# A change to a kernel

A Trainium2 kernel in raw Bass. Each change is traced through the code before it is run; then its result is given, and at the end why.

## The inputs

The reference program's inputs, by name, type and shape:

~~~text
x: float32 [2, 2048, 512]
condB_tauraws: float32 [2]
cond_256: float32 [2, 128]
condB_bn2: float32 [2]
cond_1024: float32 [2, 512]
itok_B_0_30: int32 [2]
itok_B_0_8: int32 [2]
itok_B_0_7: int32 [2]
L0_cond_tau_ctx: float32 []
L0_cond_Wg: float32 [512, 1024]
L0_cond_bg: float32 [512]
L0_cond_Wn1: float32 [128, 512]
L0_cond_bn1: float32 [128]
L0_cond_Wsoma: float32 [512, 512]
L0_cond_bsoma: float32 [512]
L0_cond_Wtemp: float32 [512, 512]
L0_cond_btemp: float32 [512]
L0_cond_Wout: float32 [512, 512]
L0_cond_gamma: float32 [512]
L0_cond_beta: float32 [512]
L1_cond_W: float32 [32, 512, 512]
L1_cond_b: float32 [32, 512]
L2_cond_W1: float32 [10, 512, 128]
L2_cond_b1: float32 [10, 128]
L2_cond_W2: float32 [10, 128, 512]
L2_cond_b2: float32 [10, 512]
L2_cond_gamma: float32 [10, 512]
L2_cond_beta: float32 [10, 512]
L3_cond_weight: float32 [8, 512, 512]
L3_cond_bias: float32 [8, 512]
~~~

## The kernel

This version passes the check below. Parts that the changes do not touch are left out, as marked.

~~~python
from contextlib import ExitStack
import concourse.bass as bass
from concourse import mybir
P = 128
BLK = 512
ALU = mybir.AluOpType
ACT = mybir.ActivationFunctionType
# ... lines 8 to 13 stand in the diff
        engine.wait_ge(semaphore, count)
def residual_chain_kernel(nc: bass.Bass, t: dict, out: bass.AP):
    B, SEQ, E = t["x"].shape
    NC = E // P
    NBLK = B * SEQ // BLK
    PER_SEQ = SEQ // BLK
    TILES = BLK // P
    D = t["condB_tauraws"].shape[0]
    H = t["L0_cond_Wn1"].shape[0]
    A = t["L2_cond_W1"].shape[2]
# ... lines 24 to 29 stand in the diff
    mod_rows = nc.dram_tensor("mod_scratch", (D, BLK), F32, kind="Internal").ap()
    with ExitStack() as ctx:
        def sb(name, shape, dt=F32):
            return ctx.enter_context(nc.sbuf_tensor(name, shape, dt))
        def sem(name):
            return ctx.enter_context(nc.semaphore(name))
# ... lines 36 to 40 left out
        wn2_h, wn2_l = sb("wn2_h", [P, D], F32R), sb("wn2_l", [P, D], F32R)
        x_tok = sb("x_tok", [P, 2, E])
# ... lines 43 to 49 stand in the diff
        soma = sb("soma", [P, NC, BLK])
        gate = sb("gate", [P, 2, BLK])
        t_h, t_l = sb("t_h", [P, NC, BLK], F32R), sb("t_l", [P, NC, BLK], F32R)
        s_h, s_l = sb("s_h", [P, NC, BLK], F32R), sb("s_l", [P, NC, BLK], F32R)
# ... lines 54 to 65 left out
        w_blend = sb("w_blend", [P, D, NC])
        taus = sb("taus", [P, 1 + D])
# ... lines 68 to 73 stand in the diff
        nbias = sb("nbias", [P, TILES])
        newton = sb("newton", [P, 3, TILES])
        const = sb("const", [P, 4, TILES])
        l2names = ["b1", "lb1", "b2", "gamma2", "beta2", "b1b2", "beta_b2"]
        seq = {n: sb("seq_" + n, [P, B, NC]) for n in l2names}
        idx = sb("idx", [1, 8], I32)
        pt = [ctx.enter_context(nc.psum_tensor(f"pt{i}", [P, 512], F32)) for i in range(2)]
        pc = [ctx.enter_context(nc.psum_tensor(f"pc{i}", [P, 512], F32)) for i in range(2)]
        pm = [ctx.enter_context(nc.psum_tensor(f"pm{i}", [P, 512], F32)) for i in range(4)]
        u_bank = [pt[1], pc[0], pc[1], pt[1]]
# ... lines 84 to 89 stand in the diff
        small_in, wide_in = sem("small_in"), sem("wide_in")
        weight_in = [sem(f"weight_in{n}") for n in range(6)]
        idx_in = sem("idx_in")
        l1_in = [[sem(f"l1_in{b}{half}") for half in range(2)] for b in range(B)]
        l2_in, l3_in = ([sem(f"{n}{b}") for b in range(B)] for n in ("l2_in", "l3_in"))
        lw_in, b3_in = sem("lw_in"), sem("b3_in")
        yn_in, yx_in = sem("yn_in"), sem("yx_in")
        out_done = [sem(f"out_done{s}") for s in range(2)]
        setup_done, setup_v = sem("setup_done"), sem("setup_v")
        consts_v, consts_a = sem("consts_v"), sem("consts_a")
        w_turned, w_hi, w_lo = sem("w_turned"), sem("w_hi"), sem("w_lo")
        tx_done, h1_mm, u_mm, v_mm, mod_mm, soma_mm, wt_mm, wo_mm = (
            sem(n) for n in ("tx_done", "h1_mm", "u_mm", "v_mm", "mod_mm", "soma_mm", "wt_mm", "wo_mm"))
        xcopy, h1_gelu, h1_hi, soma_g, mod_raw, mod_t, z_t, temp_hi, gate_t, s_hi, ln_out = (
            sem(n) for n in ("xcopy", "h1_gelu", "h1_hi", "soma_g", "mod_raw", "mod_t", "z_t", "temp_hi",
                             "gate_t", "s_hi", "ln_out"))
# ... lines 106 to 113 stand in the diff
            sem(n) for n in ("y_hi", "x2_hi", "x2_all", "relu_done", "hid_hi", "n2_act", "n2_dve", "x3_hi"))
        (y_sum, y_lo, x2_lo, hid_lo, ln2_stats, ln2_mv, x3_sum, x3_lo, out_ready) = (
            sem(n) for n in ("y_sum", "y_lo", "x2_lo", "hid_lo", "ln2_stats", "ln2_mv", "x3_sum", "x3_lo",
                             "out_ready"))
        ln2_rstd, stats_seen = sem("ln2_rstd"), sem("stats_seen")
        l1_hi, l1_lo, l2_hi, l2_lo, l3_hi, l3_lo = (
            sem(n) for n in ("l1_hi", "l1_lo", "l2_hi", "l2_lo", "l3_hi", "l3_lo"))
        l1_eye, l3_eye, l3_turned, bias_done = (sem(n) for n in ("l1_eye", "l3_eye", "l3_turned", "bias_done"))
# ... lines 122 to 131 left out
        l1_raw = [x_t, stage_b]
        l2_raw = [mod[:, :, :], stage_b[:, 0:2, :]]
        l3_raw = stage_b[:, :, :]
        def adapter_parts(b):
# ... lines 136 to 146 stand in the diff
        def block_of(scratch, i):
            return scratch[bass.ds(i, 1)].rearrange("a p k e -> (a p) k e")
        L0W = [
            ("wn1", t["L0_cond_Wn1"].rearrange("(n p) c -> p n c", p=P), gate[:, 0:1, :]),
            ("wg_ctx", t["L0_cond_Wg"][:, E:2 * E].rearrange("(n p) c -> p n c", p=P), stage_a),
            ("wg_x", t["L0_cond_Wg"][:, 0:E].rearrange("(n p) c -> p n c", p=P), stage_b),
            ("wsoma", t["L0_cond_Wsoma"].rearrange("(n p) c -> p n c", p=P), soma),
# ... lines 154 to 162 left out
        def w_dest(n, k):
            if n == WN1:
                return (w[:, :, :].rearrange("p a b -> p (a b)") for w in (wn1_h, wn1_l))
            h, lo, at = [None, (wg_h, wg_l, NC), (wg_h, wg_l, 0), (ws_h, ws_l, 0), (wt_h, wt_l, 0),
# ... lines 167 to 174 left out
        def l3_bank(j, k):
            if isinstance(j, int) and j == NBLK - 2:
                return [pm[0], pm[1], pt[1], pt[0]][k]
            return [pm[0], pm[1], pm[2], pm[3] if last_block(j) else pt[0]][k]
        def x_first(j):
            return x_tok[:, j, :] if j < 2 else ctx_t[:, j - 2, :]
        @block.sync
        def _(sp):
            def load_weight(n):
                _, src, raw = L0W[n]
                if n == WTEMP:
                    sp.wait_ge(w_turned, W_BEFORE[WGC] + 4)
                if n == WOUT:
# ... lines 188 to 206 stand in the diff
                sp.dma_start(block_of(n_scratch, j), stage_a[:, :, :]).then_inc(n_out, 16)
            load_x(0, 0)
            load_x(0, 1)
            load_weight(WN1)
            load_x(0, 2)
            load_x(0, 3)
            load_weight(WGC)
            with nc.allow_non_contiguous_dma(reason="bias columns, a few hundred words"):
                sp.dma_start(col_bn1[:, :], t["L0_cond_bn1"].rearrange("(p k) -> p k", k=1)).then_inc(small_in, 16)
                for n, src in (("bsoma", "L0_cond_bsoma"), ("bg", "L0_cond_bg"), ("btemp", "L0_cond_btemp"),
                               ("gamma", "L0_cond_gamma"), ("beta", "L0_cond_beta")):
                    sp.dma_start(cols[n][:, :], t[src].rearrange("(k p) -> p k", p=P)).then_inc(small_in, 16)
                for d in range(D):
# ... lines 220 to 240 stand in the diff
                step(i)
            sp.wait_ge(idx_in, 48)
# ... lines 243 to 250 left out
            def cols_of(src, n):
                return src[bass.ds(n, 1), :].rearrange("a (k p) -> p (a k)", p=P)
            def load_l1_half(b, half):
                src = t["L1_cond_W"][bass.ds(cat(b), 1)].rearrange("a (k p) o -> p (a k) o", p=P)
# ... lines 255 to 265 left out
            def load_b3(b):
                sp.dma_start(mod[:, b, :], t["L3_cond_bias"][bass.ds(subj(b), 1), :].rearrange(
                    "a c -> (a c)").partition_broadcast(P)).then_inc(b3_in, 16)
            def load_n_half(i, dest, half):
                part = slice(2 * half, 2 * half + 2)
                sp.dma_start(dest, block_of(n_scratch, i)[:, part, :]).then_inc(yn_in, 16)
            def load_xt_half(i, half):
                part = slice(2 * half, 2 * half + 2)
                sp.dma_start(ctx_t[:, part, :], block_of(xt_scratch, i)[:, part, :]).then_inc(yx_in, 16)
            def load_y(i):
# ... lines 276 to 282 stand in the diff
            def store_out(j, k):
                sp.wait_ge(out_ready, j * TILES + k + 1)
                sp.dma_start(tile_of(out_tiles, j, k), out_tile(j, k)).then_inc(out_done[k % 2], 16)
            store_xt(LAST)
            with nc.allow_non_contiguous_dma(reason="bias columns, a few hundred words"):
                for b in range(B):
                    sp.dma_start(seq["b1"][:, b, :], cols_of(t["L1_cond_b"], cat(b))).then_inc(lw_in, 16)
# ... lines 290 to 301 stand in the diff
            load_xt_half(0, 0)
            load_l1_half(0, 0)
# ... lines 304 to 308 left out
            sp.wait_ge(temp_hi, NBLK * NC)
            sp.wait_ge(temp_lo, NBLK * NC)
            load_l3(0)
# ... lines 312 to 320 stand in the diff
            load_b3(1)
            sp.wait_ge(l3_turned, NC)
# ... lines 323 to 345 left out
            for s in range(2):
                sp.wait_ge(out_done[s], 16 * 2 * NBLK)
        @block.gpsimd
        def _(pool):
            nc.gpsimd.memset(ident[:, :], 0.0).then_inc(pool_step, 1)
            pool.wait_ge(pool_step, 1)
            nc.gpsimd.affine_select(out=ident[:, :], in_=ident[:, :], compare_op=ALU.not_equal, fill=1.0,
                                    base=0, pattern=[[-1, P]], channel_multiplier=1).then_inc(setup_done, 1)
            with nc.allow_non_contiguous_dma(reason="bias columns, a few hundred words"):
# ... lines 355 to 358 left out
            for n, src in enumerate(("itok_B_0_30", "itok_B_0_8", "itok_B_0_7")):
                pool.dma_start(idx[0:1, 2 * n:2 * n + 2], t[src].rearrange("(a k) -> a k", a=1)).then_inc(idx_in, 16)
            eps, minus_half, minus_three, half = (const[:, q, :] for q in range(4))
# ... lines 362 to 368 stand in the diff
                nc.gpsimd.tensor_tensor(nbias[:, :], mv[:, :, 0], half, ALU.mult).then_inc(pool_step, 1)
                pool.wait_ge(pool_step, at + 1)
                nc.gpsimd.tensor_tensor(y, v, minus_half, ALU.pow).then_inc(pool_step, 1)
                pool.wait_ge(pool_step, at + 3)
# ... lines 373 to 378 stand in the diff
                nc.gpsimd.tensor_tensor(q, q, y, ALU.mult).then_inc(pool_step, 1)
                pool.wait_ge(pool_step, at + 7)
                nc.gpsimd.tensor_tensor(rstd[:, :], q, minus_half, ALU.mult).then_inc(pool_step, 1)
# ... lines 382 to 389 stand in the diff
                pool.wait_ge(ctx_scan, i * NC + NC)
                nc.gpsimd.tensor_tensor(carry[:, 0, :], ctx_t[:, :, BLK - 1],
                                        keep[:, k:k + 1].to_broadcast([P, NC]),
                                        ALU.mult).then_inc(ctx_carry, 1)
            def carry_traces(i, m, k):
                pool.wait_ge(traces, i * (D * NC) + (m + 1) * D)
# ... lines 396 to 416 stand in the diff
                    nc.gpsimd.tensor_tensor(chunk[:, o], chunk[:, o], ident[:, :], ALU.add).then_inc(eye, 1)
            def l1_residual(b):
                for half in range(2):
                    pool.wait_ge(l1_in[b][half], 16)
                    add_eye([l1_raw[b][:, 2 * half + q, :] for q in range(2)], 2 * half, l1_eye)
# ... lines 422 to 424 left out
            def linear_lo(b):
                wh, wl = l1_w(b)
                for k in range(NC):
                    pool.wait_ge(l1_hi, b * NC + k + 1)
                    nc.gpsimd.tensor_tensor(wl[:, k, :], l1_raw[b][:, k, :], wh[:, k, :].bitcast(F32),
                                            ALU.subtract).then_inc(l1_lo, 1)
# ... lines 431 to 448 left out
        def _(pe):
            def product(acc, pairs, start=True, stop=True):
                n = len(pairs)
                for q, (ah, al, bh, bl) in enumerate(pairs):
                    nc.tensor.matmul(acc, ah, bh, start=start and q == 0, stop=False)
                    nc.tensor.matmul(acc, ah, bl, start=False, stop=False)
                    last = nc.tensor.matmul(acc, al, bh, start=False, stop=stop and q == n - 1)
                return last
            def turn(acc, sources, stop=True):
                for q, src in enumerate(sources):
                    last = nc.tensor.matmul(acc[:, q * P:(q + 1) * P], src, ident[:, :], is_transpose=True,
                                            start=(q == 0), stop=stop and (q == 3), skip_group_check=True)
                return last
            def out_cols(m):
                return slice(m * P, (m + 1) * P)
            def prepare(n, chunks):
                pe.wait_ge(weight_in[n], 16)
                raw = L0W[n][2]
                for k in chunks:
# ... lines 468 to 471 left out
                    pieces = ([raw[:, 0, out_cols(q)] for q in range(4)] if n == WN1 else
                              [raw[:, q, out_cols(k)] for q in range(4)])
                    turn(pm[c % 4], pieces).then_inc(w_turned, 1)
            def prepare_behind(lists, m):
                for n, chunks in lists[m]:
                    prepare(n, chunks)
# ... lines 478 to 507 stand in the diff
                    after(pe, soma_g, i * NC)
                if m == 3:
                    pe.wait_ge(ctx_scan, i * NC + 1)
                product(u_bank[m][:, :], of_x(wg_h, wg_l, NC, out_cols(m))).then_inc(u_mm, 1)
            def mod_product(i):
                pe.wait_ge(h1_hi, i + 1)
                pe.wait_ge(h1_lo, i + 1)
                product(pt[0][0:D, :], [(wn2_h[:, :], wn2_l[:, :], h_h[:, :], h_l[:, :])]).then_inc(mod_mm, 1)
            def v_chunk(i, m):
# ... lines 517 to 520 left out
                product(v_bank[m][:, :], of_x(wg_h, wg_l, 0, out_cols(m))).then_inc(v_mm, 1)
# ... lines 522 to 527 left out
            def temp_product(j, chunks):
                for c in chunks:
                    pe.wait_ge(temp_hi, j * NC + (c + 1))
                    pe.wait_ge(temp_lo, j * NC + (c + 1))
                    for m in range(NC):
                        if c == 0:
                            after(pe, ln_out, j * TILES + (m - 3))
                        o = out_cols(m)
                        nc.tensor.matmul(pm[m][:, :], wt_h[:, c, o], t_h[:, c, :], start=(c == 0), stop=False)
                        nc.tensor.matmul(pm[m][:, :], wt_h[:, c, o], t_l[:, c, :], start=False, stop=False)
                        last = nc.tensor.matmul(pm[m][:, :], wt_l[:, c, o], t_h[:, c, :], start=False,
                                                stop=(c == NC - 1))
                        if c == NC - 1:
                            last.then_inc(wt_mm, 1)
            def out_product(j, k):
                if k == 0:
                    pe.wait_ge(gate_t, j * NC + NC)
                    pe.wait_ge(s_hi, j * NC + NC)
                    pe.wait_ge(s_lo, j * NC + NC)
                tok = out_cols(k)
                product(pm[k][:, :], [(s_h[:, c, tok], s_l[:, c, tok], wo_h[:, c, :], wo_l[:, c, :])
                                      for c in range(NC)]).then_inc(wo_mm, 1)
            def step_end(i, first=False):
                for m in range(NC):
                    v_chunk(i, m)
                if first:
                    ready(WOUT)
                for k in range(TILES):
                    out_product(i - 1, k)
# ... lines 557 to 566 stand in the diff
                mod_product(i)
# ... lines 568 to 582 stand in the diff
            for m in range(NC):
                u_chunk(0, m)
# ... lines 585 to 590 left out
                v_chunk(0, m)
                prepare_behind(BEHIND_V, m)
# ... lines 593 to 604 stand in the diff
            temp_product(0, (2, 3))
            mod_product(1)
            u_chunk(1, 2)
            u_chunk(1, 3)
# ... lines 609 to 619 stand in the diff
                    pe.wait_ge(l3_hi, b * NC + k - 1)
                    pe.wait_ge(l3_lo, b * NC + k - 1)
                turn(bank, [l3_raw[:, q, out_cols(k)] for q in range(4)]).then_inc(l3_turned, 1)
            def turn_y(i, c, shared=False):
# ... lines 624 to 629 left out
                turn(pt[c % 2], [n_tile(i, k)[:, out_cols(c)] for k in range(TILES)]).then_inc(ty_done, 1)
            def l1_product(i, b, m, between=None):
# ... lines 632 to 638 left out
                o = out_cols(m)
                wh, wl = l1_w(b)
                pairs = of_x(wh, wl, 0, o)
                product(pc[m % 2][:, :], pairs[:2], stop=False)
                if between:
                    between()
                product(pc[m % 2][:, :], pairs[2:], start=False).then_inc(l1_mm, 1)
            def w1_product(i, b):
                if isinstance(i, int):
                    pe.wait_ge(l2_hi, b * 2 + 2)
                    pe.wait_ge(l2_lo, b * 2 + 2)
# ... lines 650 to 655 stand in the diff
                pe.wait_ge(x2_lo, i * NC + NC)
                product(pc[0][:, :], pairs[3:], start=False).then_inc(w1_mm, 1)
            def xx_product(i, b, k):
# ... lines 659 to 661 left out
                if k < (2 if last_block(i) else 3):
                    after(pe, out_ready, i * TILES + (k - 3))
                tok = out_cols(k)
                turn(pm[k], [x_t[:, c, tok] for c in range(NC)], stop=False)
# ... lines 666 to 717 left out
            def last_step2(i, b):
# ... lines 719 to 732 left out
                for c in range(NC):
                    pe.wait_ge(x3_hi, i * NC + c + 1)
                    pe.wait_ge(x3_lo, i * NC + c + 1)
                    for k in range(TILES):
# ... lines 737 to 739 left out
                        last = nc.tensor.matmul(bank[:, :], t_l[:, c, tok], wh[:, c, :], start=False,
# ... lines 741 to 784 left out
            with pe.Fori(PER_SEQ + 1, LAST) as i:
# ... lines 786 to 788 left out
        def _(act):
            def prepare(n, chunks):
                for k in chunks:
# ... lines 792 to 794 left out
                    nc.scalar.activation(hi, pm[c % 4][:, :], ACT.Identity, scale=W_SCALE[n]).then_inc(w_hi, 1)
# ... lines 796 to 808 stand in the diff
            def hidden(i):
                act.wait_ge(h1_mm, i + 1)
                after(act, h1_lo, i)
                after(act, mod_out, i * 16)
                nc.scalar.activation(h1[:, :], pt[0][:, :], ACT.Gelu, bias=col_bn1[:, 0:1]).then_inc(h1_gelu, 1)
                act.wait_ge(h1_gelu, i + 1)
                after(act, mod_mm, i)
                nc.scalar.activation(h_h[:, :], h1[:, :], ACT.Identity).then_inc(h1_hi, 1)
# ... lines 817 to 836 left out
            def soma_gelu(i, m):
                act.wait_ge(soma_mm, i * NC + (m + 1))
                after(act, s_prod, i * NC + (m - 3))
                nc.scalar.activation(soma[:, m, :], s_bank[m][:, :], ACT.Gelu,
                                     bias=cols["bsoma"][:, m:m + 1]).then_inc(soma_g, 1)
# ... lines 842 to 861 left out
            def traces_part(i, last=False):
# ... lines 863 to 873 left out
                soma_gelu(i, 2)
# ... lines 875 to 896 stand in the diff
            nc.scalar.activation(w_blend[:, :, :], dblend[:, :, :], ACT.Tanh, scale=0.5).then_inc(consts_a, 1)
# ... lines 898 to 906 left out
            soma_gelu(0, 1)
# ... lines 908 to 918 stand in the diff
            gates(0, lambda: mod_tanh(1))
            prepare(WOUT, range(NC))
            traces_part(1)
            with act.Fori(2, LAST) as i:
                step(i)
            step(LAST, last=True)
            def linear_hi(b, chunks):
                for k in chunks:
                    act.wait_ge(l1_eye, b * NC + k + 1)
                    nc.scalar.activation(l1_w(b)[0][:, k, :], l1_raw[b][:, k, :], ACT.Identity).then_inc(l1_hi, 1)
            def adapter_hi(b):
                act.wait_ge(l2_in[b], 32)
                for raw, wh, _ in adapter_parts(b):
                    nc.scalar.activation(wh, raw, ACT.Identity).then_inc(l2_hi, 1)
            def subject_hi(b, k, bank):
                act.wait_ge(l3_turned, b * NC + k + 1)
                nc.scalar.activation(l3_w(b)[0][:, k, :], bank[:, :], ACT.Identity).then_inc(l3_hi, 1)
            def y_hi_part(i, c):
                act.wait_ge(y_sum, i * NC + (c + 1))
                if c == 0:
                    after(act, l1_mm, i * NC)
                nc.scalar.activation(x_h[:, c, :], ctx_t[:, c, :], ACT.Identity,
                                     bias=cols["beta"][:, c:c + 1]).then_inc(y_hi, 1)
# ... lines 942 to 948 stand in the diff
                                     bias=seq["b1b2"][:, b, m:m + 1]).then_inc(x2_hi, 1)
            def x2_beta(i, b, m):
                after(act, x3_sum, i * NC + (m - 3))
                act.wait_ge(x2_hi, i * NC + (m + 1))
                nc.scalar.activation(soma[:, m, :], x_t[:, m, :], ACT.Identity,
                                     bias=seq["beta_b2"][:, b, m:m + 1]).then_inc(x2_all, 1)
            def x3_hi_part(j, m):
                after(act, l3_mm, j * TILES)
                act.wait_ge(x3_sum, j * NC + (m + 1))
                nc.scalar.activation(t_h[:, m, :], gate[:, m % 2, :], ACT.Identity).then_inc(x3_hi, 1)
            def relu_part(i, b):
                act.wait_ge(w1_mm, i + 1)
                after(act, hid_lo, i)
                nc.scalar.activation(h1[:, :], pc[0][:, :], ACT.Relu, bias=seq["lb1"][:, b, 0:1]).then_inc(relu_done, 1)
# ... lines 963 to 1040 left out
        def _(dve):
            def f32(ap):
                return ap.bitcast(F32)
            def prepare(n, chunks):
                for k in chunks:
# ... lines 1046 to 1048 left out
                    nc.vector.scalar_tensor_tensor(lo, pm[c % 4][:, :], W_SCALE[n], f32(hi), ALU.mult,
                                                   ALU.subtract).then_inc(w_lo, 1)
# ... lines 1051 to 1061 stand in the diff
                    after(dve, ctx_carry, i)
                nc.vector.tensor_tensor_scan(ctx_t[:, c, :], alpha[:, 0:1].to_broadcast([P, BLK]), u_bank[c][:, :],
                                             carry[:, 0, c:c + 1], ALU.mult, ALU.add).then_inc(ctx_scan, 1)
            def hidden_lo(i):
                dve.wait_ge(h1_hi, i + 1)
                after(dve, mod_mm, i)
                nc.vector.tensor_tensor(h_l[:, :], h1[:, :], f32(h_h[:, :]), ALU.subtract).then_inc(h1_lo, 1)
            def gate_soma(j, m):
                dve.wait_ge(gate_t, j * NC + (m + 1))
                dve.wait_ge(soma_g, j * NC + (m + 1))
                nc.vector.scalar_tensor_tensor(gate[:, m % 2, :], gate[:, m % 2, :], 1.0, soma[:, m, :],
                                               ALU.add, ALU.mult).then_inc(s_prod, 1)
            def gated_soma_lo(j, m):
                after(dve, wo_mm, j * TILES)
                dve.wait_ge(s_hi, j * NC + (m + 1))
# ... lines 1077 to 1107 left out
            def scan_traces(i, m):
                for d, tr in enumerate((tr0, tr1)):
                    dve.wait_ge(prods, i * (D * NC) + (m * D + d + 1))
                    nc.vector.tensor_tensor_scan(tr[:, m % 2, :], alpha[:, 1 + d:2 + d].to_broadcast([P, BLK]),
                                                 tr[:, m % 2, :], carry[:, D - d, m:m + 1], ALU.mult,
                                                 ALU.add).then_inc(traces, 1)
# ... lines 1114 to 1129 left out
            def traces_part(i, last=False):
# ... lines 1131 to 1134 left out
                scan_traces(i, 0)
# ... lines 1136 to 1140 left out
                scan_traces(i, 1)
                temporal_lo(i, 0)
                norm_stats(i - 1, 0)
                gate_x(i, 2)
# ... lines 1145 to 1153 stand in the diff
                blend_traces(i, 2)
# ... lines 1155 to 1168 stand in the diff
                traces_part(i, last)
            nc.vector.memset(keep[:, :], 1.0).then_inc(setup_v, 1)
            nc.vector.memset(carry[:, :, :], 0.0).then_inc(setup_v, 1)
# ... lines 1172 to 1182 stand in the diff
            for d in range(D):
                nc.vector.tensor_tensor(dblend[:, d, :], blend[:, d, :], blend[:, 1 - d, :],
                                        ALU.subtract).then_inc(setup_v, 1)
            nc.vector.tensor_scalar(cols["bg"][:, :], cols["bg"][:, :], 0.5, None, ALU.mult).then_inc(setup_v, 1)
            nc.vector.tensor_scalar(cols["btemp"][:, :], cols["btemp"][:, :], 0.5, None, ALU.mult).then_inc(setup_v, 1)
            nc.vector.tensor_scalar(col_bn2[0:D, :], col_bn2[0:D, :], 0.5, None, ALU.mult).then_inc(consts_v, 1)
            dve.wait_ge(consts_a, 2)
            nc.vector.tensor_scalar(alpha[:, :], alpha[:, :], 0.5, 0.5, ALU.mult, ALU.add).then_inc(setup_v, 1)
            nc.vector.tensor_scalar(w_blend[:, :, :], w_blend[:, :, :], 0.125, 0.125, ALU.mult,
                                    ALU.add).then_inc(setup_v, 1)
            dve.wait_ge(setup_v, 8 + D)
            nc.vector.tensor_scalar(wn2_h[:, :], col_wn2[:, :], 1.0, None, ALU.mult).then_inc(setup_v, 1)
            dve.wait_ge(setup_v, 9 + D)
            nc.vector.tensor_tensor(wn2_l[:, :], col_wn2[:, :], f32(wn2_h[:, :]), ALU.subtract).then_inc(consts_v, 1)
# ... lines 1197 to 1211 left out
            scan_traces(0, 0)
# ... lines 1213 to 1216 left out
            scan_traces(0, 1)
# ... lines 1218 to 1233 stand in the diff
            scan_context(1, 0)
            scan_context(1, 1)
# ... lines 1236 to 1240 left out
            with dve.Fori(2, LAST) as i:
                step(i)
            step(LAST, last=True)
            def biases():
                dve.wait_ge(lw_in, 16 * 5 * B)
                nc.vector.tensor_tensor(seq["b1b2"][:, :, :], seq["b1"][:, :, :], seq["b2"][:, :, :], ALU.add)
                nc.vector.tensor_tensor(seq["beta_b2"][:, :, :], seq["beta2"][:, :, :], seq["b2"][:, :, :],
                                        ALU.subtract).then_inc(bias_done, 1)
            def subject_lo(b, k, bank):
                dve.wait_ge(l3_hi, b * NC + k + 1)
                wh, wl = l3_w(b)
                nc.vector.tensor_tensor(wl[:, k, :], bank[:, :], f32(wh[:, k, :]),
                                        ALU.subtract).then_inc(l3_lo, 1)
            def y_sum_part(i, c):
# ... lines 1255 to 1257 left out
                nc.vector.scalar_tensor_tensor(ctx_t[:, c, :], pt[c % 2][:, :], cols["gamma"][:, c:c + 1],
                                               ctx_t[:, c, :], ALU.mult, ALU.add).then_inc(y_sum, 1)
            def y_lo_part(i, c):
                dve.wait_ge(y_hi, i * NC + (c + 1))
                nc.vector.scalar_tensor_tensor(x_l[:, c, :], ctx_t[:, c, :], cols["beta"][:, c:c + 1],
                                               f32(x_h[:, c, :]), ALU.add, ALU.subtract).then_inc(y_lo, 1)
# ... lines 1264 to 1269 stand in the diff
                dve.wait_ge(tn_done, j * NC + (m + 1))
                dve.wait_ge(x2_all, j * NC + (m + 1))
# ... lines 1272 to 1274 left out
                nc.vector.scalar_tensor_tensor(gate[:, m % 2, :], n2_bank(j, m)[:, :], seq["gamma2"][:, b, m:m + 1],
                                               soma[:, m, :], ALU.mult, ALU.add).then_inc(x3_sum, 1)
            def x3_lo_part(j, m):
                after(dve, l3_mm, j * TILES)
                dve.wait_ge(x3_hi, j * NC + (m + 1))
                nc.vector.tensor_tensor(t_l[:, m, :], gate[:, m % 2, :], f32(t_h[:, m, :]),
                                        ALU.subtract).then_inc(x3_lo, 1)
            def hid_lo_part(i):
                dve.wait_ge(hid_hi, i + 1)
                nc.vector.tensor_tensor(h_l[:, :], h1[:, :], f32(h_h[:, :]), ALU.subtract).then_inc(hid_lo, 1)
# ... lines 1285 to 1301 left out
            def step2(i, b, bp, weights=False):
                last = last_block(i)
# ... lines 1304 to 1424 left out
~~~

## The check

Each version is built for the chip and then run in the instruction-level simulator with its race detector on. The run must end, and the outputs must be finite and agree with the reference within bounds. A version can fail by a data race, a semaphore race, a deadlock, NaN or inf, wrong values, a read of memory that it has not written, or a refusal by the build. The simulator fills memory that was never written with NaN and refuses most reads of bytes that still belong to an earlier tile.

## Change 1, to the kernel above

~~~diff
--- before.py
+++ after.py
@@ -8,6 +8,7 @@
 F32 = mybir.dt.float32
 F32R = mybir.dt.float32r
 I32 = mybir.dt.int32
+U16 = mybir.dt.uint16
 EPS = 1e-5
 def after(engine, semaphore, count):
     if not isinstance(count, int) or count > 0:
@@ -24,6 +25,7 @@
     LAST = NBLK - 1
     assert NC == 4 and TILES == 4 and D == 2 and B == 2 and H == P and A == P and NBLK == 8
     x_tiles = t["x"].rearrange("b (n p) e -> (b n) p e", p=P)
+    x_halves = t["x"].rearrange("b n e -> (b n) e").bitcast(U16)
     out_tiles = out.rearrange("b (n p) e -> (b n) p e", p=P)
     n_scratch = nc.dram_tensor("n_scratch", (NBLK, P, TILES, E), F32, kind="Internal").ap()
     xt_scratch = nc.dram_tensor("xt_scratch", (NBLK, P, NC, BLK), F32, kind="Internal").ap()
@@ -43,7 +45,7 @@
         x_h, x_l = sb("x_h", [P, NC, BLK], F32R), sb("x_l", [P, NC, BLK], F32R)
         x_t = sb("x_t", [P, NC, BLK])
         ctx_t = sb("ctx_t", [P, NC, BLK])
-        c_h, c_l = sb("c_h", [P, NC, BLK], F32R), sb("c_l", [P, NC, BLK], F32R)
+        x_pairs, x_planes = sb("x_pairs", [P, NC, BLK]), sb("x_planes", [P, NC, BLK])
         h1 = sb("h1", [P, BLK])
         h_h, h_l = sb("h_h", [P, BLK], F32R), sb("h_l", [P, BLK], F32R)
         mod = sb("mod", [P, D, BLK])
@@ -68,6 +70,7 @@
         alpha = sb("alpha", [P, 1 + D])
         carry = sb("carry", [P, 1 + D, NC])
         keep = sb("keep", [P, 2])
+        gone = sb("gone", [P, NC])
         stats = sb("stats", [P, TILES, 6])
         mv = sb("mv", [P, TILES, 2])
         rstd = sb("rstd", [P, TILES])
@@ -84,6 +87,7 @@
         v_bank = [pc[0], pc[1], pt[1], pc[0]]
         s_bank = [pc[1], pt[1], pc[0], pc[1]]
         x_in = [sem(f"x_in{s}") for s in range(2)]
+        x_turned, x_spread = sem("x_turned"), sem("x_spread")
         first_in = [sem(f"first_in{s}") for s in range(2)]
         mod_out, mod_in = sem("mod_out"), sem("mod_in")
         xt_out, n_out = sem("xt_out"), sem("n_out")
@@ -106,8 +110,8 @@
         xlo, ctx_scan, z_sum, h1_lo, s_prod, s_lo, gated, prods, traces, blended, temp_lo, ln_stats, ln_mv = (
             sem(n) for n in ("xlo", "ctx_scan", "z_sum", "h1_lo", "s_prod", "s_lo", "gated", "prods", "traces",
                              "blended", "temp_lo", "ln_stats", "ln_mv"))
-        ctx_carry, tr_carry, pool_step, ln_rstd = (
-            sem(n) for n in ("ctx_carry", "tr_carry", "pool_step", "ln_rstd"))
+        ctx_carry, tr_carry, pool_step, ln_rstd, x_woven = (
+            sem(n) for n in ("ctx_carry", "tr_carry", "pool_step", "ln_rstd", "x_woven"))
         (ty_done, l1_mm, tn_done, w1_mm, xx_mm, l3_mm) = (
             sem(n) for n in ("ty_done", "l1_mm", "tn_done", "w1_mm", "xx_mm", "l3_mm"))
         (y_hi, x2_hi, x2_all, relu_done, hid_hi, n2_act, n2_dve, x3_hi) = (
@@ -136,11 +140,13 @@
             return [(l2_raw[b][:, 0, :].rearrange("p (k a) -> p k a", k=NC),) + w1_w(b),
                     (l2_raw[b][:, 1, :],) + w2_w(b)]
         def n_tile(i, k):
-            if isinstance(i, int) and i == 0:
-                return x_tok[:, k, :] if k < 2 else gate[:, k - 2, :]
-            if isinstance(i, int) and i == 1:
-                return soma[:, k, :]
-            return s_h[:, k, :].bitcast(F32)
+            return (x_planes if isinstance(i, int) and i == 1 else x_pairs)[:, k, :]
+        def x2_parts_of(i):
+            return (t_h, t_l) if isinstance(i, int) and i == 0 else (s_h, s_l)
+        pairs16 = x_pairs[:, :, :].rearrange("p k q -> p (k q)").bitcast(U16).rearrange("p (g q) -> p g q", q=BLK)
+        planes16 = x_planes[:, :, :].rearrange("p k q -> p (k q)").bitcast(U16).rearrange(
+            "p (c w q) -> p c w q", w=2, q=BLK)
+        words16 = x_t[:, :, :].rearrange("p k q -> p (k q)").bitcast(U16).rearrange("p (c q w) -> p c q w", w=2, q=BLK)
         block = ctx.enter_context(nc.Block())
         def tile_of(tiles, i, j):
             return tiles[bass.ds(i * TILES + j, 1)].rearrange("a p e -> (a p) e")
@@ -188,19 +194,28 @@
                     sp.wait_ge(w_turned, W_BEFORE[WTEMP] + 4)
                 sp.dma_start(raw[:, :, :], src).then_inc(weight_in[n], 16)
             def load_x(i, j):
-                if isinstance(i, int) and i == 0:
-                    loaded = x_in[j] if j < 2 else first_in[j - 2]
-                    sp.dma_start(x_first(j), tile_of(x_tiles, 0, j)).then_inc(loaded, 16)
-                    return
-                sp.wait_ge(tx_done, i * TILES + (j - 1))
-                sp.dma_start(x_tok[:, j % 2, :], tile_of(x_tiles, i, j)).then_inc(x_in[j % 2], 16)
+                loaded = x_in[j] if j < 2 else first_in[j - 2]
+                sp.dma_start(x_first(j), tile_of(x_tiles, i, j)).then_inc(loaded, 16)
+            def turn_x(i):
+                after(sp, x_spread, (i - 1) * 64)
+                sp.dma_start(pairs16, x_halves[bass.ds(i * BLK, BLK), :], transpose=True).then_inc(x_turned, 16)
+            def spread_x(i):
+                sp.wait_ge(x_turned, i * 16)
+                after(sp, x_woven, (i - 1) * NC)
+                for half in range(2):
+                    for s in range(2):
+                        sp.dma_start(planes16[64 * s:64 * s + 64, :, half, :],
+                                     pairs16[half::2, s::2, :]).then_inc(x_spread, 16)
             def spread_mod(i):
                 sp.wait_ge(mod_t, i + 1)
                 sp.dma_start(mod_rows, h1[0:D, :]).then_inc(mod_out, 16)
                 sp.wait_ge(mod_out, i * 16 + 16)
                 sp.dma_start(mod[:, :, :], mod_rows.partition_broadcast(P)).then_inc(mod_in, 16)
             def store_xt(i):
-                sp.wait_ge(xcopy, i * TILES + TILES)
+                if isinstance(i, int) and i == 0:
+                    sp.wait_ge(xcopy, TILES)
+                else:
+                    sp.wait_ge(x_woven, i * NC)
                 sp.dma_start(block_of(xt_scratch, i), x_t[:, :, :]).then_inc(xt_out, 16)
             def store_n(j):
                 sp.wait_ge(ln_out, j * TILES + TILES)
@@ -220,21 +235,17 @@
                     sp.dma_start(blend[:, d, :], t["cond_1024"][d, :].rearrange("(k p) -> p k", p=P)).then_inc(small_in, 16)
             load_weight(WGX)
             load_weight(WSOMA)
-            load_x(1, 0)
-            load_x(1, 1)
+            turn_x(1)
             load_weight(WTEMP)
             store_xt(0)
+            spread_x(1)
             spread_mod(0)
             load_weight(WOUT)
-            load_x(1, 2)
-            load_x(1, 3)
             def step(i):
-                load_x(i + 1, 0)
-                load_x(i + 1, 1)
+                turn_x(i + 1)
                 store_xt(i)
+                spread_x(i + 1)
                 spread_mod(i)
-                load_x(i + 1, 2)
-                load_x(i + 1, 3)
                 store_n(i - 1)
             step(1)
             with sp.Fori(2, LAST) as i:
@@ -276,7 +287,7 @@
                 sp.wait_ge(ty_done, i * NC)
                 sp.wait_ge(n_out, i * 16 + 16)
                 for half in range(2):
-                    load_n_half(i, s_h[:, 2 * half:2 * half + 2, :].bitcast(F32), half)
+                    load_n_half(i, x_pairs[:, 2 * half:2 * half + 2, :], half)
                 sp.wait_ge(y_lo, i * NC)
                 for half in range(2):
                     load_xt_half(i, half)
@@ -290,12 +301,12 @@
                     sp.dma_start(seq["lb1"][:, b, 0:1], cols_of(t["L2_cond_b1"], lang(b))).then_inc(lw_in, 16)
                     for n, src in (("b2", "L2_cond_b2"), ("gamma2", "L2_cond_gamma"), ("beta2", "L2_cond_beta")):
                         sp.dma_start(seq[n][:, b, :], cols_of(t[src], lang(b))).then_inc(lw_in, 16)
-            sp.wait_ge(tx_done, NBLK * TILES)
-            sp.wait_ge(n_out, 16)
-            load_n_half(0, x_tok[:, :, :], 0)
-            sp.wait_ge(s_hi, LAST * NC)
-            sp.wait_ge(s_lo, LAST * NC)
-            load_n_half(0, gate[:, :, :], 1)
+            sp.wait_ge(x_spread, LAST * 64)
+            sp.wait_ge(n_out, 32)
+            for half in range(2):
+                load_n_half(0, x_pairs[:, 2 * half:2 * half + 2, :], half)
+            for half in range(2):
+                load_n_half(1, x_planes[:, 2 * half:2 * half + 2, :], half)
             spread_mod(LAST)
             sp.wait_ge(xt_out, NBLK * 16)
             sp.wait_ge(prods, (LAST * NC + 2) * D)
@@ -312,9 +323,6 @@
             sp.wait_ge(y_lo, NC)
             load_xt_half(1, 0)
             load_xt_half(1, 1)
-            sp.wait_ge(s_prod, NBLK * NC)
-            load_n_half(1, soma[:, 0:2, :], 0)
-            load_n_half(1, soma[:, 2:4, :], 1)
             sp.wait_ge(l2_hi, 2)
             sp.wait_ge(l2_lo, 2)
             load_b3(0)
@@ -362,7 +370,7 @@
             for c, value in ((eps, EPS), (minus_half, -0.5), (minus_three, -3.0), (half, 0.5)):
                 nc.gpsimd.memset(c, value).then_inc(pool_step, 1)
             pool.wait_ge(pool_step, 5)
-            def norm_scale(at, j, have_mv, done):
+            def norm_scale(at, j, have_mv, done, between=None):
                 v, y, q = newton[:, 0, :], newton[:, 1, :], newton[:, 2, :]
                 pool.wait_ge(have_mv, j * TILES + TILES)
                 nc.gpsimd.tensor_tensor(v, mv[:, :, 1], eps, ALU.add).then_inc(pool_step, 1)
@@ -373,6 +381,8 @@
                 nc.gpsimd.tensor_tensor(q, y, y, ALU.mult).then_inc(pool_step, 1)
                 pool.wait_ge(pool_step, at + 4)
                 nc.gpsimd.tensor_tensor(q, q, v, ALU.mult).then_inc(pool_step, 1)
+                if between:
+                    between()
                 pool.wait_ge(pool_step, at + 5)
                 nc.gpsimd.tensor_tensor(q, q, minus_three, ALU.add).then_inc(pool_step, 1)
                 pool.wait_ge(pool_step, at + 6)
@@ -382,8 +392,8 @@
                 nc.gpsimd.tensor_tensor(nbias[:, :], q, nbias[:, :], ALU.mult).then_inc(done, 1)
                 pool.wait_ge(pool_step, at + 8)
                 pool.wait_ge(done, j + 1)
-            def norm1_scale(j):
-                norm_scale(j * 8 + 5, j, ln_mv, ln_rstd)
+            def norm1_scale(j, between=None):
+                norm_scale(j * 8 + 5, j, ln_mv, ln_rstd, between)
             def norm2_scale(j):
                 norm_scale(j * 8 + (5 + NBLK * 8), j, ln2_mv, ln2_rstd)
             def carry_context(i, k):
@@ -396,21 +406,38 @@
                 nc.gpsimd.tensor_tensor(carry[:, 1:1 + D, m], stage_b[:, m % 2::2, BLK - 1],
                                         keep[:, k:k + 1].to_broadcast([P, D]),
                                         ALU.mult).then_inc(tr_carry, 1)
-            def step(i, first=False, ends=False):
+            def weave_x(i, c):
+                pool.wait_ge(x_spread, i * 64)
+                pool.wait_ge(xt_out, i * 16)
+                pool.wait_ge(gated, i * NC + (c + 1 - NC))
+                nc.gpsimd.tensor_tensor(gone[:, c:c + 1], keep[:, 0:1], keep[:, 1:2], ALU.mult)
+                nc.gpsimd.tensor_copy(words16[:, c, :, :], planes16[:, c, :, :].rearrange(
+                    "p w q -> p q w")).then_inc(x_woven, 1)
+            def step(i, first=False, ends=False, last=False):
                 k = 0 if ends else 1
                 carry_context(i, k)
-                for m in range(NC - 1):
-                    carry_traces(i, m, k)
-                if not first:
-                    norm1_scale(i - 1)
-                carry_traces(i, NC - 1, k)
+                carry_traces(i, 0, k)
+                if not last:
+                    weave_x(i + 1, 0)
+                    weave_x(i + 1, 1)
+                carry_traces(i, 1, k)
+                if not last:
+                    weave_x(i + 1, 2)
+                if first:
+                    carry_traces(i, 2, k)
+                else:
+                    norm1_scale(i - 1, lambda: carry_traces(i, 2, k))
+                carry_traces(i, 3, k)
+                if not last:
+                    weave_x(i + 1, 3)
             pool.wait_ge(setup_v, 4)
             step(0, first=True)
             with pool.Fori(1, PER_SEQ - 1) as i:
                 step(i)
             step(PER_SEQ - 1, ends=True)
-            with pool.Fori(PER_SEQ, NBLK) as i:
+            with pool.Fori(PER_SEQ, LAST) as i:
                 step(i)
+            step(LAST, last=True)
             def add_eye(chunks, first, eye):
                 for q, chunk in enumerate(chunks):
                     o = slice((first + q) * P, (first + q + 1) * P)
@@ -478,30 +505,25 @@
             def ready(n):
                 pe.wait_ge(w_hi, W_BEFORE[n] + W_COUNT[n])
                 pe.wait_ge(w_lo, W_BEFORE[n] + W_COUNT[n])
-            def turn_x(i, k):
-                if isinstance(i, int) and i == 0:
-                    pe.wait_ge(x_in[k] if k < 2 else first_in[k - 2], 16)
-                else:
-                    pe.wait_ge(x_in[k % 2], (i * 2 + k // 2) * 16)
-                if k == 0:
-                    after(pe, mod_raw, i)
-                if k == 1:
-                    after(pe, soma_g, i * NC - 2)
+            def turn_x(k):
+                pe.wait_ge(x_in[k] if k < 2 else first_in[k - 2], 16)
                 if k >= 2:
-                    pe.wait_ge(xcopy, i * TILES + (k - 1))
-                src = x_first(k) if isinstance(i, int) and i == 0 else x_tok[:, k % 2, :]
-                turn(pt[k % 2], [src[:, out_cols(c)] for c in range(NC)]).then_inc(tx_done, 1)
+                    pe.wait_ge(xcopy, k - 1)
+                turn(pt[k % 2], [x_first(k)[:, out_cols(c)] for c in range(NC)]).then_inc(tx_done, 1)
             def of_x(wh, wl, at, o):
                 return [(wh[:, at + c, o], wl[:, at + c, o], x_h[:, c, :], x_l[:, c, :]) for c in range(NC)]
             def h1_product(i, between=None):
                 pe.wait_ge(xcopy, i * TILES + TILES)
                 pe.wait_ge(xlo, i * TILES + TILES)
+                after(pe, mod_raw, i)
                 pairs = of_x(wn1_h, wn1_l, 0, slice(0, H))
                 product(pt[0][:, :], pairs[:2], stop=False)
                 if between:
                     between()
                 product(pt[0][:, :], pairs[2:], start=False).then_inc(h1_mm, 1)
             def u_chunk(i, m):
+                if m == 0:
+                    after(pe, soma_g, i * NC - 2)
                 if m == 1:
                     after(pe, soma_g, i * NC - 1)
                 if m == 2:
@@ -557,10 +579,7 @@
                 for m in range(NC):
                     soma_chunk(i, m)
             def step(i):
-                temp_product(i - 1, (0, 1))
-                turn_x(i, 2)
-                turn_x(i, 3)
-                temp_product(i - 1, (2, 3))
+                temp_product(i - 1, range(NC))
                 h1_product(i)
                 u_chunk(i, 0)
                 u_chunk(i, 1)
@@ -568,15 +587,12 @@
                 u_chunk(i, 2)
                 u_chunk(i, 3)
                 step_end(i)
-            def next_x(i):
-                turn_x(i + 1, 0)
-                turn_x(i + 1, 1)
             pe.wait_ge(setup_done, 1)
-            turn_x(0, 0)
-            turn_x(0, 1)
+            turn_x(0)
+            turn_x(1)
             prepare(WN1, [0])
-            turn_x(0, 2)
-            turn_x(0, 3)
+            turn_x(2)
+            turn_x(3)
             ready(WN1)
             h1_product(0, lambda: prepare(WGC, range(NC)))
             ready(WGC)
@@ -593,12 +609,8 @@
             ready(WSOMA)
             for m in range(NC):
                 soma_chunk(0, m)
-            next_x(0)
             ready(WTEMP)
-            temp_product(0, (0,))
-            turn_x(1, 2)
-            turn_x(1, 3)
-            temp_product(0, (1,))
+            temp_product(0, (0, 1))
             h1_product(1)
             u_chunk(1, 0)
             u_chunk(1, 1)
@@ -609,11 +621,8 @@
             pe.wait_ge(gate_t, NC)
             prepare(WOUT, range(NC))
             step_end(1, first=True)
-            next_x(1)
-            with pe.Fori(2, LAST) as i:
+            with pe.Fori(2, NBLK) as i:
                 step(i)
-                next_x(i)
-            step(LAST)
             def turn_l3(b, k, bank):
                 pe.wait_ge(l3_eye, (b + 1) * NC)
                 if k >= 2:
@@ -650,6 +659,7 @@
                 pe.wait_ge(x2_hi, i * NC + NC - 1)
                 pe.wait_ge(x2_lo, i * NC + NC - 1)
                 wh, wl = w1_w(b)
+                c_h, c_l = x2_parts_of(i)
                 pairs = [(wh[:, c, :], wl[:, c, :], c_h[:, c, :], c_l[:, c, :]) for c in range(NC)]
                 product(pc[0][:, :], pairs[:3], stop=False)
                 pe.wait_ge(x2_hi, i * NC + NC)
@@ -796,13 +806,14 @@
             def prepare_behind(lists, m):
                 for n, chunks in lists[m]:
                     prepare(n, chunks)
-            def copy_x(i, k):
+            def x_hi_part(i, c):
+                act.wait_ge(x_woven, i * NC + (c + 1 - NC))
+                if c == 0:
+                    act.wait_ge(soma_mm, i * NC)
+                nc.scalar.activation(x_h[:, c, :], x_t[:, c, :], ACT.Identity).then_inc(xcopy, 1)
+            def copy_x(k):
                 tok = slice(k * P, (k + 1) * P)
-                act.wait_ge(tx_done, i * TILES + (k + 1))
-                if k == 0:
-                    after(act, soma_mm, i * NC)
-                    after(act, gated, i * NC)
-                    after(act, xt_out, i * 16)
+                act.wait_ge(tx_done, k + 1)
                 src = pt[k % 2][:, :].rearrange("p (c q) -> p c q", c=NC)
                 nc.scalar.activation(x_h[:, :, tok], src, ACT.Identity)
                 nc.scalar.activation(x_t[:, :, tok], src, ACT.Identity).then_inc(xcopy, 1)
@@ -875,22 +886,19 @@
                 normalise1(i - 1, 2)
                 normalise1(i - 1, 3)
                 soma_gelu(i, 3)
-                if not last:
-                    copy_x(i + 1, 0)
                 temporal_hi(i, 3)
                 if not last:
-                    copy_x(i + 1, 1)
+                    for c in range(NC):
+                        x_hi_part(i + 1, c)
             def step(i, last=False):
-                copy_x(i, 2)
-                copy_x(i, 3)
                 gates(i - 1, lambda: hidden(i))
                 mod_tanh(i)
                 traces_part(i, last)
-            copy_x(0, 0)
-            copy_x(0, 1)
+            copy_x(0)
+            copy_x(1)
             prepare(WN1, [0])
-            copy_x(0, 2)
-            copy_x(0, 3)
+            copy_x(2)
+            copy_x(3)
             prepare(WGC, range(NC))
             act.wait_ge(consts_v, 1)
             nc.scalar.activation(alpha[:, :], taus[:, :], ACT.Tanh, scale=-0.5).then_inc(consts_a, 1)
@@ -908,11 +916,11 @@
             temporal_hi(0, 0)
             soma_gelu(0, 2)
             soma_gelu(0, 3)
-            copy_x(1, 0)
+            x_hi_part(1, 0)
+            x_hi_part(1, 1)
             temporal_hi(0, 1)
-            copy_x(1, 1)
-            copy_x(1, 2)
-            copy_x(1, 3)
+            x_hi_part(1, 2)
+            x_hi_part(1, 3)
             hidden(1)
             temporal_hi(0, 2)
             temporal_hi(0, 3)
@@ -942,7 +950,7 @@
             def x2_parts(i, b, m):
                 act.wait_ge(l1_mm, i * NC + (m + 1))
                 after(act, w1_mm, i)
-                nc.scalar.activation(c_h[:, m, :], pc[m % 2][:, :], ACT.Identity, bias=seq["b1"][:, b, m:m + 1])
+                nc.scalar.activation(x2_parts_of(i)[0][:, m, :], pc[m % 2][:, :], ACT.Identity, bias=seq["b1"][:, b, m:m + 1])
                 after(act, xx_mm, i * TILES)
                 after(act, x2_all, i * NC + (m - 3))
                 nc.scalar.activation(x_t[:, m, :], pc[m % 2][:, :], ACT.Identity,
@@ -1051,11 +1059,14 @@
             def prepare_behind(lists, m):
                 for n, chunks in lists[m]:
                     prepare(n, chunks)
-            def x_lo_part(i, k):
+            def x_lo_part(k):
                 tok = slice(k * P, (k + 1) * P)
-                dve.wait_ge(xcopy, i * TILES + (k + 1))
+                dve.wait_ge(xcopy, k + 1)
                 nc.vector.tensor_tensor(x_l[:, :, tok], x_t[:, :, tok], f32(x_h[:, :, tok]),
                                         ALU.subtract).then_inc(xlo, 1)
+            def x_lo_chunk(i, c):
+                dve.wait_ge(xcopy, i * NC + (c + 1))
+                nc.vector.tensor_tensor(x_l[:, c, :], x_t[:, c, :], f32(x_h[:, c, :]), ALU.subtract).then_inc(xlo, 1)
             def scan_context(i, c):
                 dve.wait_ge(u_mm, i * NC + (c + 1))
                 if c == 0:
@@ -1145,9 +1156,9 @@
                 modulate(i, 2)
                 blend_traces(i, 1)
                 norm_stats(i - 1, 1)
-                scan_traces(i, 2)
                 norm_stats(i - 1, 2)
                 norm_stats(i - 1, 3)
+                scan_traces(i, 2)
                 temporal_lo(i, 1)
                 gate_x(i, 3)
                 modulate(i, 3)
@@ -1155,14 +1166,11 @@
                 scan_traces(i, 3)
                 temporal_lo(i, 2)
                 blend_traces(i, 3)
-                if not last:
-                    x_lo_part(i + 1, 0)
                 temporal_lo(i, 3)
                 if not last:
-                    x_lo_part(i + 1, 1)
+                    for c in range(NC):
+                        x_lo_chunk(i + 1, c)
             def step(i, last=False):
-                x_lo_part(i, 2)
-                x_lo_part(i, 3)
                 gates(i - 1, lambda: hidden_lo(i))
                 for c in range(NC):
                     scan_context(i, c)
@@ -1172,11 +1180,11 @@
             nc.vector.memset(col_two[:, :], 2.0).then_inc(setup_v, 1)
             dve.wait_ge(setup_v, 3)
             nc.vector.memset(keep[:, 0:1], 0.0).then_inc(setup_v, 1)
-            x_lo_part(0, 0)
-            x_lo_part(0, 1)
+            x_lo_part(0)
+            x_lo_part(1)
             prepare(WN1, [0])
-            x_lo_part(0, 2)
-            x_lo_part(0, 3)
+            x_lo_part(2)
+            x_lo_part(3)
             prepare(WGC, range(NC))
             dve.wait_ge(small_in, 16 * 8)
             dve.wait_ge(wide_in, 16 * 4)
@@ -1218,16 +1226,14 @@
             temporal_lo(0, 0)
             modulate(0, 2)
             blend_traces(0, 1)
-            x_lo_part(1, 0)
             temporal_lo(0, 1)
-            x_lo_part(1, 1)
             modulate(0, 3)
-            x_lo_part(1, 2)
-            x_lo_part(1, 3)
             scan_traces(0, 2)
             blend_traces(0, 2)
             scan_traces(0, 3)
             temporal_lo(0, 2)
+            for c in range(NC):
+                x_lo_chunk(1, c)
             blend_traces(0, 3)
             hidden_lo(1)
             temporal_lo(0, 3)
@@ -1264,6 +1270,7 @@
             def x2_lo_part(i, b, m):
                 after(dve, w1_mm, i)
                 dve.wait_ge(x2_hi, i * NC + (m + 1))
+                c_h, c_l = x2_parts_of(i)
                 nc.vector.scalar_tensor_tensor(c_l[:, m, :], pc[m % 2][:, :], seq["b1"][:, b, m:m + 1],
                                                f32(c_h[:, m, :]), ALU.add, ALU.subtract).then_inc(x2_lo, 1)
             def x3_sum_part(j, b, m):
~~~

### Trace

**1. Inventory of the diff.**
- `U16` and `x_halves` are added: a bitcast view of x, 4096 rows of 1024 halves.
- `c_h`, `c_l` become `x_pairs`, `x_planes` (same size, fp32). `gone` is added, `[P, 4]`.
- New semaphores are `x_turned`, `x_spread`, `x_woven`.
- `n_tile` now reads `x_planes` for block 1, else `x_pairs`. `x2_parts_of` gives `t_h, t_l` for block 0, else `s_h, s_l`.
- Sync queue: `turn_x`, `spread_x` replace loads of blocks 1 to 7; `store_xt` waits on `x_woven`; the loads of n blocks 0 and 1 move together.
- GpSimd: `weave_x` goes between the `carry_traces` calls; `norm_scale` gets `between`; the last step is peeled.
- TensorE: `turn_x` only for block 0; new waits in `h1_product` and `u_chunk`; `temp_product` no longer split by turns in the loop.
- ScalarE: `x_hi_part` replaces `copy_x` for blocks 1 and up. VectorE: `x_lo_chunk` replaces `x_lo_part`; `norm_stats` moves ahead of `scan_traces(i, 2)`; the prologue is reordered.

**2. Layout of the transposed path.** The transpose puts half-column 128g + p at `pairs16[p, g, :]`. Element e owns half-columns 2e + w, so g = e//64 and p = 2(e%64) + w. With e = 128c + 64s + r, `pairs16[half::2, s::2, :]` yields w = half, r, c, and the target `planes16[64 * s:64 * s + 64, :, half, :]` is partition 64s + r, chunk c. `words16` re-interleaves w innermost. Shapes are [64, 4, 512] on both sides. The values map is right.

**3. Legality.** The transpose has a 2-byte dtype, an SBUF destination and is issued from sync, matching what the Trainium skill's DMA page asks. There is a single transposing stream. GpSimd's operands in `weave_x` are all SBUF, and uint16 values are exact below 2^24. Whether the builder takes the 3-D destination, the Trainium skill does not say.

**4. Reuse of x_pairs, x_planes, x_t.** `turn_x(2)` waits `x_spread` ≥ 64, the full four DMAs of block 1. `spread_x(2)` waits `x_turned` ≥ 32 and `x_woven` ≥ 4. `weave_x(1, 0)` waits `x_spread` 64, `xt_out` 16, `gated` 1. For block 7 these become 448, 112 and 25. Each count is a complete total, so these three semaphores close. The `gone` rewrite in the next step follows a spread that itself waited for the previous `x_woven`.

**5. PSUM banks after the turns were removed.** The removed `after(pe, mod_raw, i)` for `pt[0]` reappears in `h1_product`. The removed `soma_g, i * NC - 2` for `pt[1]` reappears in `u_chunk` at m = 0. `pt[1]` is `s_bank[1]`, whose gelu of block i-1 is count 4(i-1)+2 = 4i-2, which matches.

**6. Does GpSimd's steady step cycle with VectorE?** `carry_traces(i, 1)` now sits behind `weave_x(i+1, 1)`, which needs `gated` 4i+2. VectorE issues `gate_x(i, 2)` after chunks 0 and 1 and before `modulate(i, 2)`. `norm1_scale(i-1)` needs all four `norm_stats(i-1)`, now ahead of `scan_traces(i, 2)`, and its inner `carry_traces(i, 2)` needs that scan. No cycle in the printed order.

**7. Prologue on ScalarE, block 1.** The order is:
`x_hi_part(1, 0)`, `x_hi_part(1, 1)`, `temporal_hi(0, 1)`, `x_hi_part(1, 2)`, `x_hi_part(1, 3)`, `hidden(1)`, `temporal_hi(0, 2)`, `temporal_hi(0, 3)`.
`hidden(1)` begins with `act.wait_ge(h1_mm, i + 1)`, that is `h1_mm` ≥ 2. The second `h1_mm` comes only from `h1_product(1)`.

**8. What does h1_product(1) need?** It starts with `pe.wait_ge(xcopy, i * TILES + TILES)` and `pe.wait_ge(xlo, i * TILES + TILES)`: both at least 8. Block 0 gives `xlo` 4 from `x_lo_part`. The other four are `x_lo_chunk(1, 0..3)` on VectorE, and no other printed line increments `xlo`.

**9. Where does VectorE issue them?** The changed prologue reads: `scan_traces(0, 2)`, `blend_traces(0, 2)`, `scan_traces(0, 3)`, `temporal_lo(0, 2)`, then `for c in range(NC): x_lo_chunk(1, c)`, then `blend_traces(0, 3)`, `hidden_lo(1)`. Before the change, `x_lo_part(1, 3)` stood ahead of `scan_traces(0, 2)`, and so ahead of `temporal_lo(0, 2)`.

**10. Does temporal_lo(0, 2) need temporal_hi(0, 2)?** Its body is left out. Every printed low-part routine (`gated_soma_lo`, `x3_lo_part`, `hidden_lo`) waits for its high part and subtracts it. A low part of `t_h` chunk 2 cannot be right without the high part, so it needs `temp_hi` ≥ 3. `temporal_hi(0, 2)` is the third.

The cycle is then: `temporal_lo(0, 2)` waits for `temporal_hi(0, 2)`; that is queued behind `hidden(1)`; `hidden(1)` waits for `h1_product(1)`; that waits for `xlo` 8; those four `x_lo_chunk` are queued behind `temporal_lo(0, 2)`. The Trainium skill states that ScalarE and VectorE queues are strict FIFO, so nothing overtakes.

**11. Does the steady loop share this?** There `temporal_hi(i, 3)` precedes `x_hi_part(i + 1, c)`, and `temporal_lo(i, 3)` precedes `x_lo_chunk(i + 1, c)`, while `hidden(i + 1)` belongs to the next step. The orders agree; only the prologue is crossed.

**12. The n loads.** All four `load_n_half` of blocks 0 and 1 are now issued back to back on `yn_in`; formerly block 1 came after `sp.wait_ge(y_lo, NC)`. If `turn_y(0)` waits for 32 (its lines are left out), block 1's increments could help meet it. `x_planes` itself is safe: `store_xt(LAST)` already waited `x_woven` ≥ 28. This lies in the second phase, after the prologue.

**13. Weighing.** The crossed order in the prologue holds on every schedule and comes in the first blocks. The possible shared-semaphore fault on `yn_in` lies much later and would never be reached. The forecast is a hang of ScalarE, VectorE and TensorE around `hidden(1)`.

Verdict before the run: it deadlocks (chance of passing: 5 in 100).

### Result

The version deadlocked.

~~~text
DeadlockException: Deadlock detected!
simulate(): machine quiescent with 11 timeline(s) still parked — deadlock:
  Core 0: ACT waits for PE, PE waits for DVE, DVE waits for ACT.
  The program has branches, so an instruction said to be still to come may never run.
  Core 0: ACT is stuck at I-3442 (EventSemaphore, just before kernel.py:824): h1_mm (Sem141) is 1 and must be >= 2. PE I-1289 (Matmult, kernel.py:482) would add 1, but comes 12 instructions after I-1277, where PE is stuck; 1 more instruction would add to it.
  Core 0: PE is stuck at I-1277 (EventSemaphore, just before kernel.py:480): xlo (Sem159) is 4 and must be >= 8. DVE I-4434 (TensorTensor, kernel.py:1069) would add 1, but comes 1 instruction after I-4432, where DVE is stuck; 11 more instructions would add to it.
  Core 0: DVE is stuck at I-4432 (TensorTensor, kernel.py:1133): temp_hi (Sem155) is 2 and must be >= 3. ACT I-3448 (Activation, kernel.py:866) would add 1, but comes 4 instructions after I-3442, where ACT is stuck; 13 more instructions would add to it.
  Core 0: SP is 
~~~

## Trying a fix

Step 10 found it: ACT at `h1_mm` 1 of 2, PE at `xlo` 4 of 8, DVE at `temp_hi` 2 of 3; the SP line is cut. `x_lo_chunk(1, c)` must precede `temporal_lo(0, 2)`. Step 12's early block 1 increments on `yn_in` likely race too; those loads move later.

~~~diff
--- before.py
+++ after.py
@@ -306,6 +306,4 @@
             for half in range(2):
                 load_n_half(0, x_pairs[:, 2 * half:2 * half + 2, :], half)
-            for half in range(2):
-                load_n_half(1, x_planes[:, 2 * half:2 * half + 2, :], half)
             spread_mod(LAST)
             sp.wait_ge(xt_out, NBLK * 16)
@@ -324,4 +322,6 @@
             load_xt_half(1, 0)
             load_xt_half(1, 1)
+            for half in range(2):
+                load_n_half(1, x_planes[:, 2 * half:2 * half + 2, :], half)
             sp.wait_ge(l2_hi, 2)
             sp.wait_ge(l2_lo, 2)
@@ -1232,7 +1232,7 @@
             blend_traces(0, 2)
             scan_traces(0, 3)
-            temporal_lo(0, 2)
             for c in range(NC):
                 x_lo_chunk(1, c)
+            temporal_lo(0, 2)
             blend_traces(0, 3)
             hidden_lo(1)
~~~

`x_lo_chunk(1, 3)` needs `xcopy` 8, hence `x_woven` 4, hence the traces of `scan_traces(0, 3)`, which still stands ahead of it. ScalarE issues all four copies before `hidden(1)`, so `xlo` reaches 8. Block 1's n loads return to their place after `y_lo` reaches `NC`. The main remaining risk is a second-phase fault over `t_h` and `t_l`, whose ordering rests partly on left-out lines; passing looks more likely than not. Chance of passing: 77 in 100.

The patched version passed the check.

The pass confirms that the chunks ahead of `temporal_lo(0, 2)` cure the deadlock; the patched version was not run on a chip. The move of block 1's n loads adds more order than the deadlock needs. It rested on a guess at the left-out lines of `turn_y`, so the race on `yn_in` is not proven. It gives up part of the change: the early issue of those loads.

## Why change 1 failed

The deciding rule is the Trainium skill's: ScalarE and VectorE queues are strict FIFO. None of their later instructions overtakes a waiting one, and TensorE's matmuls start in program order, so a chip would hang too (not run). In the passing kernel `x_lo_part(1, 0)` to `x_lo_part(1, 3)` all preceded `temporal_lo(0, 2)`; that order was the protection.

The trace in hindsight. The forecast was right, and steps 7 to 10 decided it.

Step 10 rested on the left-out body of `temporal_lo`; the message settles that inference. Step 10 also says of every printed low-part routine, `gated_soma_lo` among them, that it "waits for its high part and subtracts it", but of `gated_soma_lo` only the wait on `s_hi` is printed.

Step 11's claim that the steady loop does not share the cycle is borne out as far as a simulator pass goes, since the patched version leaves the loop order on ScalarE and VectorE alone.

These two runs leave step 12's doubt about `yn_in` open. The failing run stopped before those loads, and the patched version moved block 1's loads behind the wait for `y_lo`, so neither run shows whether the four back to back would race.

To carry over. When a producer is moved later in an in-order engine's queue, walk every other engine's queue for a wait that the moved instruction feeds, and check that nothing the producer now sits behind needs, directly or through other engines, an instruction queued behind that wait. Moving it back earlier needs the same walk for its own suppliers, here `x_hi_part(1, 3)` and, behind it, `weave_x(1, 3)`.
